# A change to a kernel

A Trainium2 kernel in raw Bass. Each change is traced through the code before it is run; then its result is given, and at the end why.

## The inputs

From the reference program:

~~~python
kernel_name = 'mk_flamingo_gated_d1_seqx_r4_f23f47'
~~~

The reference program's inputs, by name, type and shape:

~~~text
x: float32 [32, 112, 256]
ctx_1024: float32 [32, 375, 256]
g_xattn: float32 [1]
g_ffn: float32 [1]
L0_xattn_Wq: float32 [256, 256]
L0_xattn_bq: float32 [256]
L0_xattn_Wk: float32 [256, 256]
L0_xattn_bk: float32 [256]
L0_xattn_Wv: float32 [256, 256]
L0_xattn_bv: float32 [256]
L0_xattn_Wo: float32 [256, 256]
L0_xattn_bo: float32 [256]
L0_ffn_r1_w: float32 [128, 262]
L0_ffn_r1_b: float32 [128]
L0_ffn_r2_w: float32 [32, 128]
L0_ffn_w_up: float32 [32, 1024, 256]
L0_ffn_w_down: float32 [32, 256, 512]
L0_ffn_a_up: float32 [16, 256, 256]
L0_ffn_a_down: float32 [16, 256, 128]
~~~

## The kernel

This version passes the check below. Parts that the changes do not touch are left out, as marked.

~~~python
from contextlib import ExitStack
import numpy as np
import concourse.bass as bass
from concourse import mybir
F32 = mybir.dt.float32
BF16 = mybir.dt.bfloat16
I32 = mybir.dt.int32
ALU = mybir.AluOpType
ACT = mybir.ActivationFunctionType
X = mybir.AxisListType.X
NB, T, C = 32, 112, 256
NH, DH = 16, 16
WINDOW = 128
assert T <= WINDOW
GB = 4
NG = NB // GB
NT = GB * T
HU = 4
NU = NH // HU
GU = GB * NU
NE, NGRP, INTER, AINTER = 32, 16, 512, 128
HID = 128
NST = 6
TOKENS = NB * T
CAP = int(1.25 * TOKENS / NE)
HC = CAP // 2
ROW = C + NE
FIND = 8
# ... lines 29 to 46 stand in the diff
WHOLE = "counts of up to 896 are whole in 16 bits"
WARM = 12
IDLE = {7: 24, 12: 7, 14: 2}
ABOVE = float(2 << DBITS)
KE = INTER // 128
KD = KE + 1
WE_COLS = 2 * 2 * INTER + KE * C
WA_COLS = 2 * 2 * AINTER + C
SCALE = 0.05
TAB = {}
_at = 0
for _name, _n in (("ident", 128), ("cos", T), ("sin", T), ("causal", T), ("parity", 2),
                  ("rev", NE), ("chunk", 128), ("seek", PAD), ("spare", 2), ("share", 1)):
    TAB[_name] = slice(_at, _at + _n)
    _at += _n
TAB_COLS = _at
TAB_FIRST = TAB["parity"].stop
def table():
    t = np.zeros((128, TAB_COLS), np.float32)
    t[:, TAB["ident"]] = np.eye(128)
    half = DH // 2
    freq = (1.0 / 10000.0 ** (np.arange(half, dtype=np.float32) / half)).astype(np.float32)
    ang = np.arange(T, dtype=np.float32)[None, :] * freq[:, None]
    row = np.arange(128)
    t[:, TAB["cos"]] = np.cos(ang)[row % half]
    t[:, TAB["sin"]] = np.sin(ang)[row % half] * np.where(row % DH < half, -1.0, 1.0)[:, None]
    q = np.arange(T)
    t[:T, TAB["causal"]] = np.where(q[None, :] > q[:, None], -1e30, 0.0)
    t[:, TAB["rev"]] = 1 - np.arange(NE) / NE
    t[:, TAB["parity"]] = (row[:, None] // DH) % 2 == np.arange(2)[None, :]
    t[:, TAB["chunk"]] = (row[:, None] % NE) == (row[None, :] % NE)
    t[:, TAB["seek"]] = 1 + np.arange(PAD)
    t[:, TAB["share"]] = np.where(row == NST - 1, 1.0 / C, 1.0)[:, None]
    t[:, TAB["spare"]] = TOKENS + row[:, None] + HC * np.arange(2)[None, :]
    return t
STEPS_OF = [4 ** (ROUNDS - 1 - r) for r in range(ROUNDS)]
BOUND_COLS = (CANDS + 1) * ROUNDS + CANDS + 1
SRT_COLS = BOUND_COLS + 4 * ROUNDS
def search_table():
    t = np.zeros((128, SRT_COLS), np.float32)
    for r, step in enumerate(STEPS_OF):
# ... lines 88 to 90 left out
LAY = {"chunk": slice(0, 128), "before": slice(128, 256), "spread": slice(256, 256 + 128 * LISTS)}
LAY["first"] = slice(LAY["spread"].stop, LAY["spread"].stop + 1)
LAY_COLS = LAY["first"].stop
def lists_table():
    t = np.zeros((128, LAY_COLS), np.float32)
    row = np.arange(128)
    chunk = row // GE
    t[:, LAY["chunk"]] = (row[:, None] % GE) == (row[None, :] % GE)
    t[:, LAY["before"]] = t[:, LAY["chunk"]] * (chunk[:, None] < chunk[None, :])
    for g in range(LISTS):
        t[:, LAY["spread"]][:, g * 128:(g + 1) * 128] = row[:, None] == g * GE + row[None, :] % GE
# ... lines 102 to 113 stand in the diff
        eng.wait_ge(sem, value)
class Plain:
    def __init__(self, sem):
        self.sem = sem
    def __call__(self, eng):
        eng.sem_inc(self.sem, 1)
class Chain:
    def __init__(self, eng, sem):
        self.eng, self.sem, self.base, self.n = eng, sem, 0, 0
    def __call__(self, ins, then=None):
# ... lines 124 to 126 left out
        if then:
            then(self.eng)
# ... lines 129 to 131 left out
    def leave(self, trips):
        assert self.n == self.per_trip, (self.sem, self.n, self.per_trip)
        self.base, self.n = self.outer + trips * self.per_trip, 0
FRONT = [(0, "K", 0), (2, "K", 1), (3, "V", 0), (4, "X", 0), (5, "X", 1), (6, "Q", 0), (8, "Q", 1), (11, "V", 1)]
FRONT_FIRST = [(0, "K", 0), (2, "K", 1), (4, "X", 0), (5, "X", 1), (6, "Q", 0), (7, "Q", 1), (9, "V", 0), (10, "V", 1)]
# ... lines 137 to 150 left out
XF_STATS = {10: ("mean", "min"), 12: ("max", "zeros")}
SIZES = 9
LOGITS = {1: (0, 1), 3: (2, 3), 7: (4, 5), 20: (6,)}
EARLY_ROWS = (slice(0, 16), slice(16, 24), slice(24, 28))
SHIFTED, RAISED = (3, 7, 22), (4, 8, 22)
PARTS = 9
CHOOSE = {5: ((0, 0), (0, 1)), 7: ((0, 2),), 9: ((0, 3), (0, 4)), 13: ((0, 5),), 15: ((0, 6), (1, 0), (1, 1)),
          16: ((0, 7), (0, 8)), 18: ((1, 2),), 19: ((1, 3),), 20: ((1, 4),), 22: ((1, 5), (1, 6)),
          29: ((1, 7), (1, 8)), 30: tuple((2, part) for part in range(PARTS))}
HIDDEN_ROWS, HIDDEN_BANK = 11, 1
TABLES = 13
def at_step(s, lag, front, own, prev):
    found = []
    for kind, items in enumerate(KINDS):
        items = FRONT_FIRST if kind == 0 and not own else items
        for n, (when, what, j) in enumerate(items):
            when += lag
            if kind == 0:
                assert when < STEPS
# ... lines 170 to 178 left out
BS, BO, BM = (0, 1, 2, 3), 4, (5, 6, 7)
# ... lines 180 to 189 left out
def program(nc, d, ctx):
# ... lines 191 to 194 left out
    tab = sb("tab", [128, TAB_COLS])
    ident = tab[:, TAB["ident"]]
    wts = sb("wts", [T, NB, NE])
# ... lines 198 to 202 left out
    r2t = sb("r2t", [HID, NE])
    slot_row = sb("slot_row", [HC, 2, NE], I32)
    pairs = [ctx.enter_context(nc.psum_tensor(f"pair{i}", [128, 2, 512], F32)) for i in range(2)]
    banks = [pairs[i // 2][:, i % 2, :] for i in range(4)]
    banks += [ctx.enter_context(nc.psum_tensor(f"bank{i}", [128, 512], F32)) for i in range(4, 8)]
# ... lines 208 to 210 left out
    def take(parts, shape, dt=F32):
        n = int(np.prod(shape))
        words = n if dt in (F32, I32) else (n + 1) // 2
        a = arena[:, used[0]:used[0] + words]
        used[0] += words
        assert used[0] <= ARENA, used[0]
        a = a if dt == F32 else a.bitcast(dt)
        names = "abcd"[:len(shape)]
        if len(shape) > 1:
            a = a.rearrange(f"p ({' '.join(names)}) -> p {' '.join(names)}", **dict(zip(names, shape)))
        return a[0:parts]
    wq, wk, wv = (take(128, [2, C]) for _ in range(3))
    ctxt = [take(128, [2, NT]) for _ in range(2)]
    xin = take(T, [GB, C])
    xn = take(T, [GB, C])
    xnt = take(128, [2, NT])
    proj = [take(128, [NT]) for _ in range(2)]
    prot = [take(128, [NT]) for _ in range(2)]
    assert NG % 2 == 0
    qt = [take(128, [2, NT])]
    kt = [take(128, [2, NT])]
    free_early = used[0]
    qt.append(take(128, [2, NT]))
    kt.append(take(128, [2, NT]))
# ... lines 235 to 255 left out
    xft = we[1][0][:, 0:2 * NT].rearrange("p (c t) -> p c t", c=2)
    stt = we[1][0][0:NST, 2 * NT:3 * NT]
    pcos = [we[1][1][:, i * NT:(i + 1) * NT] for i in range(2)]
    warm = we[1][0][0:T, 0:NT // 2]
    size = we[1][0][0:T, 3 * NT:3 * NT + GB * C].rearrange("p (b c) -> p b c", b=GB)
    used[0] = 0
    prb, w0, w1 = (take(T, [NB, NE]) for _ in range(3))
    top8, key8 = (take(T, [NB, 8]) for _ in range(2))
    sc = take(T, [CHB, NCH, NE])
    sc_flat = sc.rearrange("p j c e -> p (j c e)")
    col = [take(T, [NB]) for _ in range(4)]
    assert used[0] <= free_early
    se = take(128, [CHB * T])
    F16 = mybir.dt.float16
    digit_bits = [take(128, [CHB * T], I32) for _ in range(DIGITS)]
    digit = [take(128, [CHB * T], F16) for _ in range(DIGITS)]
    live = [digit[0]] + [take(128, [CHB * T], F16) for _ in range(DIGITS - 1)]
    over = take(128, [CHB * T], F16)
    junk = [take(128, [CHB * T], F16) for _ in range(CANDS)]
    srt = take(128, [SRT_COLS])
    reached, scalar_cand = take(128, [CANDS + 1]), take(128, [2])
    needed = take(128, [CANDS + 1], F16)
    cnt = take(128, [4], F16)
# ... lines 279 to 288 stand in the diff
    at = [take(128, [PAD], I32).bitcast(mybir.dt.uint32) for _ in range(LISTS)]
    shift = take(128, [PAD])
    row_id = [take(128, [PAD]) for _ in range(LISTS)]
    ones = take(128, [T])
    used[0] = 0
    xr = [take(HC, [2, ROW]) for _ in range(4)]
    xet = [take(128, [2, CAP]) for _ in range(2)]
    th = [take(128, [CAP]) for _ in range(2)]
    gs = [take(128, [CAP]) for _ in range(2)]
    hh = [take(128, [KD, CAP]) for _ in range(2)]
    yt = [take(128, [2, CAP]) for _ in range(2)]
    yr = [take(HC, [2, C]) for _ in range(2)]
    fill = hpre[0:HC, 0:2 * ROW].rearrange("p (s c) -> p s c", s=2)
    zero = hpre[0:HC, 0:2 * C].rearrange("p (s c) -> p s c", s=2)
# ... lines 303 to 339 left out
    def attention_done(eng):
        for s, v in GV.items():
# ... lines 342 to 354 left out
    def keep_warm(times, weights, data, bank=BS[0]):
        for _ in range(times):
            nc.tensor.matmul(banks[bank][0:T, 0:NT], weights, data, start=True, stop=True)
# ... lines 358 to 363 left out
    def load_expert(e, j):
        for i in range(PIECES):
            cols = slice(i * PIECE, (i + 1) * PIECE)
# ... lines 367 to 376 left out
    s_counted, s_base, s_placed, s_found = sem("chosen_counted"), sem("bases"), sem("row_ids"), sem("rows_found")
    s_slot, s_wake = sem("slot_rows"), sem("search_nearly_done")
    s_lay, s_live, s_regrouped, s_bound, s_spread = (sem(n) for n in (
        "lists_tables_in", "last_digits_ready", "digits_regrouped", "bounds_found", "bounds_spread"))
    s_second, s_based = sem("second_scores_kept"), sem("second_bases_kept")
# ... lines 382 to 385 left out
    assert EARLY_ROWS[-1].stop == EARLY
    LATE = slice(EARLY, NB)
    def bound_at(r):
        at = r * (CANDS + 1) + CANDS
        return srt[:, at:at + 1]
    def ahead(r, first, n):
        at = BOUND_COLS + 4 * r + first
        return srt[:, at:at + n]
    def routing_scalar(act):
# ... lines 395 to 399 left out
        for h in range(2):
            act.wait_ge(s_set, h + 1)
            nc.scalar.copy(se[:, h * GB * T:(h + 1) * GB * T], banks[2 + h][:, 0:GB * T]).then_inc(s_kept, 1)
        for k in range(DIGITS):
            for r in range(ROUNDS):
                act.wait_ge(s_cand, (ROUNDS + 1) * k + r + 1)
                signal(act, nc.scalar.activation(scalar_cand, ahead(r, 0, 2),
                                                 ACT.Identity, bias=bound_at(r)), s_sc, ROUNDS * k + r + 1)
                with nc.allow_low_precision(reason=WHOLE):
                    nc.scalar.activation(junk[2], live[k], ACT.Sign, bias=scalar_cand[:, 0:1], accum_out=cnt[:, 2:3])
# ... lines 410 to 416 stand in the diff
            at = start + (b - rows.start) * NE
            last = nc.tensor.matmul(banks[bank][0:T, at:at + NE], hpre[:, b * T:(b + 1) * T], r2t[:],
                                    start=True, stop=True)
        last.then_inc(s_lg, 1)
    def routing_tensor(pe):
        attention_done(pe)
        logits(pe, LATE, BS[0])
        for j in range(CHB):
            if j % GB == 0:
                pe.wait_ge(s_scr, j // GB + 1)
            last = nc.tensor.transpose(banks[2 + j // GB][:, (j % GB) * T:(j % GB + 1) * T],
                                       sc_flat[:, j * 128:(j + 1) * 128], ident[0:T, 0:T])
            if j % GB == GB - 1:
                last.then_inc(s_set, 1)
        pe.wait_ge(s_cand, 1)
# ... lines 432 to 443 stand in the diff
            nc.tensor.matmul(banks[4][:, 1:2], half, cnt[:, 3:4], start=False, stop=True).then_inc(s_tot, 1)
            pe.wait_ge(s_cand, r // ROUNDS * (ROUNDS + 1) + r % ROUNDS + 2)
        pe.wait_ge(s_bound, 1)
        for g in range(LISTS):
            last = nc.tensor.matmul(banks[5][:, 2 * g:2 * g + 2], lay[:, LAY["spread"]][:, g * 128:(g + 1) * 128], bound,
# ... lines 449 to 461 stand in the diff
        nc.tensor.matmul(out, lay[:, LAY["chunk"]], counts[:, g, 0:2], start=False, stop=True).then_inc(s_base, 1)
    over_b = lambda a, n: a.unsqueeze(1).to_broadcast([T, n, NE])
    over_e = lambda a: a.unsqueeze(2).to_broadcast([T, a.shape[1], NE])
    def shift_logits(dve, link, rows, bank, count, start=0):
        n = rows.stop - rows.start
        dve.wait_ge(s_lg, count)
        lg = banks[bank][0:T, start:start + n * NE].rearrange("p (b e) -> p b e", e=NE)
        link(nc.vector.tensor_reduce(col[0][:, rows], lg, X, ALU.max))
        link(nc.vector.tensor_tensor(w0[:, rows, :], lg, over_e(col[0][:, rows]), ALU.subtract))
        dve.sem_inc(s_sub, 1)
    def choose(dve, link, rows, part, count):
# ... lines 473 to 476 left out
        if part == 0:
            dve.wait_ge(s_e, count)
            link(nc.vector.tensor_reduce(c[1], u, X, ALU.add))
            link(nc.vector.reciprocal(c[2], c[1]))
        elif part == 1:
            link(nc.vector.tensor_tensor(p, u, over_e(c[2]), ALU.mult))
        elif part in (2, 6):
            values, out = (prb, top8) if part == 2 else (w0, key8)
# ... lines 485 to 487 left out
        elif part == 3:
            link(nc.vector.tensor_tensor(v, p, second(top8), ALU.subtract))
        elif part == 4:
            link(nc.vector.scalar_tensor_tensor(u, v, 0.0, over_b(tab[0:T, TAB["rev"]], n), ALU.is_ge, ALU.mult))
        elif part == 5:
            link(nc.vector.scalar_tensor_tensor(u, v, 0.0, u, ALU.is_gt, ALU.add))
        elif part == 7:
            link(nc.vector.tensor_tensor(v, u, second(key8), ALU.is_ge))
        elif part == 8:
            for b in range(rows.start, rows.stop, min(n, CHB)):
                at = slice(b, b + min(n, CHB))
                first = b % CHB
                last = nc.vector.tensor_tensor(sc[:, first:first + min(n, CHB), b // CHB, :], prb[:, at, :], w1[:, at, :],
                                               ALU.mult)
            link(last)
    def token_weights(link, part):
        if part == 0:
            link(nc.vector.tensor_tensor(col[0], top8[:, :, 0], top8[:, :, 1], ALU.add))
        elif part == 1:
            link(nc.vector.reciprocal(col[3], col[0]))
        elif part == 2:
            link(nc.vector.tensor_scalar(col[3], col[3], gates[0:T, 2:3], None, ALU.mult))
        else:
            chunk = part - 3
            at = slice(chunk * CHB, (chunk + 1) * CHB)
            nc.vector.tensor_tensor(wts[:, at, :], sc[:, :, chunk, :], over_e(col[3][:, at]), ALU.mult).then_inc(s_wts, 1)
    def routing_vector(dve, link):
        attention_done(dve)
        nc.vector.memset(counts[:, :, 0], 0.0)
        for j, n in enumerate((CAP, CAP - NCH * TAKEN // 2, 2 * CAP - TOKENS, -1)):
            nc.vector.memset(needed[:, j:j + 1], -n / NCH)
        nc.vector.tensor_copy(same, tab[:, TAB["chunk"]])
        nc.vector.tensor_scalar(half, tab[:, TAB["chunk"]], 0.5, None, ALU.mult)
        for g in range(LISTS):
            nc.vector.tensor_copy(place[g][:, LT:], tab[:, TAB["seek"]])
        link(nc.vector.tensor_scalar(shift, tab[:, TAB["seek"]], -1.0, None, ALU.add))
        shift_logits(dve, link, LATE, BS[0], NG)
        for part in range(PARTS):
            choose(dve, link, LATE, part, len(EARLY_ROWS) + 1)
        dve.sem_inc(s_scr, 1)
        def take_digit(k, h):
            half_of = slice(h * GB * T, (h + 1) * GB * T)
            shift = DBITS * (DIGITS - 1 - k)
            link(nc.vector.tensor_scalar(digit_bits[k][:, half_of], se.bitcast(I32)[:, half_of], shift, (1 << DBITS) - 1,
                                         ALU.logical_shift_right, ALU.bitwise_and))
        def to_float(k, h):
            half_of = slice(h * GB * T, (h + 1) * GB * T)
            link(nc.vector.tensor_scalar(digit[k][:, half_of], digit_bits[k][:, half_of], 1.0, None, ALU.add))
        def beside(n):
            if n < 4 * (DIGITS - 1):
# ... lines 538 to 542 left out
            else:
                token_weights(link, n - 4 * (DIGITS - 1))
# ... lines 545 to 549 left out
        for k in range(DIGITS):
            if k:
                top = found[:, k - 1:k]
                nc.vector.tensor_scalar(over, live[k - 1], top, ABOVE, ALU.is_gt, ALU.mult)
                link(nc.vector.scalar_tensor_tensor(live[k], live[k - 1], top, digit[k], ALU.is_equal, ALU.mult))
                link(nc.vector.tensor_tensor(live[k], live[k], over, ALU.add))
                if k == DIGITS - 1:
                    dve.sem_inc(s_live, 1)
            link(nc.vector.memset(bound_at(0), -1.0))
            dve.sem_inc(s_cand, 1)
            for r in range(ROUNDS):
                for j, n in ((0, CHB * T), (1, KEPT)):
                    with nc.allow_low_precision(reason=WHOLE):
                        last = nc.vector.scalar_tensor_tensor(junk[j][:, 0:n], live[k][:, 0:n],
                                                              bound_at(r),
                                                              ahead(r, 2 + j, 1).to_broadcast([128, n]), ALU.add, ALU.is_ge,
                                                              accum_out=cnt[:, j:j + 1])
# ... lines 567 to 569 left out
                signal(dve, nc.vector.scalar_tensor_tensor(reached, banks[4][:, 0:CANDS + 1], 0.0,
                                                           srt[:, r * (CANDS + 1):(r + 1) * (CANDS + 1)],
                                                           ALU.is_ge, ALU.mult, accum_out=bound_at(r + 1)),
                       s_cand, (ROUNDS + 1) * k + r + 2)
            link(nc.vector.tensor_scalar(found[:, k:k + 1], bound_at(ROUNDS), -1.0, None, ALU.mult))
        link(nc.vector.tensor_reduce(low, found, X, ALU.add))
        link(nc.vector.tensor_scalar(low, low, DIGITS + 0.5, 2 * ABOVE, ALU.is_lt, ALU.mult))
        nc.vector.tensor_copy(bound[:, 0:1], found[:, DIGITS - 1:DIGITS])
        link(nc.vector.tensor_tensor(bound[:, 1:2], found[:, DIGITS - 1:DIGITS], low, ALU.add))
        dve.sem_inc(s_bound, 1)
# ... lines 580 to 586 stand in the diff
                link(last)
                list_rows(dve, link, 0, slice(0, HALF))
            elif (i + 1) * FIND == HALF + 2 * FIND:
                list_slots(dve, 0, 0, banks[5][0:HC, 0:GE]).then_inc(s_slot, 1)
            elif i == FINDS - 1 - WAKE:
                link(last)
                dve.sem_inc(s_wake, 1)
        link(last)
# ... lines 595 to 614 stand in the diff
    def list_rows(dve, link, g, some):
        row = row_id[g][:, some]
        link(nc.vector.scalar_tensor_tensor(row, at[g][:, some], lay[:, LAY["first"]], shift[:, some], ALU.add, ALU.subtract))
# ... lines 618 to 624 stand in the diff
        "xet_ready", "rows_turned", "up_done", "tanh_ready", "hidden_ready", "down_done", "yt_ready",
        "y_turned", "y_ready"))
    s_gs = sem("gated")
    LAST = NE - 4
    def experts_sync(sp):
        with nc.sync.Fori(0, NE // 4 - 1) as i:
            for j in range(4):
                sp.wait_ge(s_yt, 4 * i + j + 1)
                load_expert(4 * i + j + 4, j)
                if j % 2 == 1:
                    load_adapter(2 * i + j // 2 + 2, j // 2)
    def experts_pool(pool):
# ... lines 637 to 642 left out
        def add(e):
# ... lines 644 to 647 left out
            for h in range(2):
                if e == NE - 1 and h == 1:
                    pool.wait_ge(s_yr, NE + 1)
                nc.gpsimd.indirect_dma_start(d["out"], bass.IndirectOffsetOnAxis(
                    ap=slot_row[:, h, e:e + 1], axis=0), yr[e % 2][:, h, :], None,
                    compute_op=ALU.add).then_inc(s_added, 16)
        for h in range(2):
            pool.wait_ge(s_slot, h + 1)
            for e in range(4):
# ... lines 657 to 664 stand in the diff
        pool.wait_ge(s_added, 32 * NE)
    def experts_scalar(act):
        def rows_turned(e, j):
            act.wait_ge(s_xrt, e + 1)
            nc.scalar.copy(xet[j % 2].rearrange("p c t -> p (c t)"), banks[4][:, 0:2 * CAP]).then_inc(s_xet, 1)
        def expert(e, j, last):
            for k in range(KD):
                n, m = KD * e + k, KD * j + k
                act.wait_ge(s_up, n + 1)
# ... lines 674 to 679 left out
            nc.scalar.copy(yt[j % 2].rearrange("p o t -> p (o t)"), banks[5][:, 0:2 * CAP]).then_inc(s_yts, 1)
        rows_turned(0, 0)
        for j in range(4):
            expert(j, j, False)
        with nc.scalar.Fori(1, NE // 4 - 1) as i:
            for j in range(4):
                expert(4 * i + j, j, False)
        for j in range(4):
            expert(NE - 4 + j, j, j == 3)
    def experts_vector(dve, link):
        def turned(e, j, halves=False):
            dve.wait_ge(s_yw, e + 1)
            wait(dve, s_added, 32 * (e - 1))
            for h in range(2):
                last = nc.vector.tensor_scalar(yr[j % 2][:, h, :], banks[7][0:HC, h * C:(h + 1) * C],
                                               xr[j][:, h, bass.ds(C + e, 1)], None, ALU.mult)
                if halves or h == 1:
                    last.then_inc(s_yr, 1)
        def expert(e, j, first, listing=False):
            for k in range(KD):
                if k == 1 and not first:
                    turned(e - 1, (j - 1) % 4)
                n, m = KD * e + k, KD * j + k
                dve.wait_ge(s_th, n + 1)
                signal(dve, nc.vector.scalar_tensor_tensor(gs[m % 2], th[m % 2], 1.0, banks[m % 4][:, 0:CAP],
                                                           ALU.add, ALU.mult), s_gs, n + 1)
                if k == 0:
                    wait(dve, s_yt, e - 1)
                if k < KE:
                    nc.vector.tensor_tensor(hh[j % 2][:, k, :], gs[m % 2], banks[m % 4][:, CAP:2 * CAP],
                                            ALU.mult).then_inc(s_hh, 1)
                else:
# ... lines 712 to 729 stand in the diff
        turned(NE - 1, 3, True)
    def experts_tensor(pe):
        def turn_rows(e, j, loads):
            pe.wait_ge(s_xr[j], 32 * loads)
            wait(pe, s_xet, e)
            for c in range(2):
                for h in range(2):
                    last = nc.tensor.transpose(banks[4][:, c * CAP + h * HC:c * CAP + (h + 1) * HC],
                                               xr[j][:, h, c * 128:(c + 1) * 128], ident[0:HC, 0:HC])
            last.then_inc(s_xrt, 1)
        def up(e, j, k):
            n, m = KD * e + k, KD * j + k
            wait(pe, s_hh, n - 3)
            w, width, at = (we[j // 2][j % 2], INTER, k * 128) if k < KE else (wa[j // 2], AINTER, 0)
            for part in range(2):
                for c in range(2):
                    col0 = c * 2 * width + part * width + at
                    last = nc.tensor.matmul(banks[m % 4][:, part * CAP:(part + 1) * CAP], w[:, col0:col0 + 128],
# ... lines 748 to 757 left out
            if k == KD - 1:
                last.then_inc(s_yt, 1)
        def turn_back(e, j):
            pe.wait_ge(s_yts, e + 1)
            wait(pe, s_yr, e)
            if isinstance(e, int) and e == 0:
                pe.wait_ge(s_based, 1)
            for h in range(2):
                for o in range(2):
# ... lines 767 to 775 stand in the diff
                pe.wait_ge(s_xet, e + 1)
                for k in range(KD):
                    up(e, j, k)
                    if k == 0 and not (first and j == 0):
                        turn_back(e - 1, (j - 1) % 4)
                    if k >= 2:
                        down(e, j, k - 2)
                if j < 3:
                    turn_rows(e + 1, j + 1, loads)
                elif not last_four:
                    turn_rows(e + 1, 0, loads + 1)
                down(e, j, KD - 2)
# ... lines 788 to 802 stand in the diff
        turn_back(NE - 1, 3)
    @block.sync
    def _(sp):
        nc.sync.dma_start(ctxt[0], d["ctx"][0]).then_inc(s_ctx[0], 16)
        nc.sync.dma_start(xin, x_rows[:, 0:GB, :]).then_inc(s_xin, 16)
        nc.sync.dma_start(wq, d["wq"]).then_inc(s_wq, 16)
        for dst, name in ((wv, "wv"), (wo, "wo"), (r1t, "r1t"), (r1s, "r1s"), (r1b, "r1b"), (r2t[:], "r2t")):
            nc.sync.dma_start(dst, d[name]).then_inc(s_const, 16)
        def fill_slots():
            sp.wait_ge(s_filled, 1)
            nc.sync.dma_start(d["rows"][TOKENS:TOKENS + CAP, :].rearrange("(s p) c -> p s c", p=HC),
                              fill).then_inc(s_fo, 16)
            nc.sync.dma_start(d["out"][TOKENS:TOKENS + CAP, :].rearrange("(s p) c -> p s c", p=HC),
# ... lines 816 to 839 left out
        sp.sem_inc(s_xfc, 1)
# ... lines 841 to 843 left out
        nc.sync.dma_start(lay, d["lists"]).then_inc(s_lay, 16)
        nc.sync.dma_start(regroup, d["regroup"]).then_inc(s_lay, 16)
        load_pair(1, 1)
        sp.wait_ge(s_wts, NCH)
        nc.sync.dma_start(t_rows[:, :, C:C + NE], wts[:]).then_inc(s_wout, 16)
        experts_sync(sp)
    @block.gpsimd
    def _(pool):
        link = Chain(pool, s_pool)
        nc.gpsimd.memset(hpre[0:HC, 0:2 * ROW], 0.0).then_inc(s_filled, 1)
        nc.gpsimd.memset(half_pow[:, 0:4], -0.5)
        link(nc.gpsimd.memset(half_pow[:, 4:8], 0.5))
        def ln1_rstd(n):
            wait(pool, s_mv1, n + 1)
            plain(pool)
            link(nc.gpsimd.tensor_scalar(tmp4, mv1[:, :, 1], 1e-5, None, ALU.add))
            signal(pool, nc.gpsimd.tensor_tensor(rs1, tmp4, half_pow[:, 0:4], ALU.pow), s_rs1, n + 1)
        def add_bias(n, par):
# ... lines 862 to 865 left out
            for b in range(GB):
                last = nc.gpsimd.tensor_tensor(x1[par][:, b, :], xin[:, b, :], gbo, ALU.add)
            signal(pool, last, s_xb, n + 1)
        def rope(n, par, z):
            wait(pool, s_rot, 4 * n + z + 1)
            link(nc.gpsimd.tensor_tensor(prot[z % 2].rearrange("p (b t) -> p b t", b=GB),
                                         prot[z % 2].rearrange("p (b t) -> p b t", b=GB),
                                         tab[:, TAB["sin"]].unsqueeze(1).to_broadcast([128, GB, T]), ALU.mult))
# ... lines 874 to 879 left out
            signal(pool, nc.gpsimd.tensor_tensor(dst, pcos[z % 2], prot[z % 2], ALU.add), s_rope, 4 * n + z + 1)
        def spread(n, par, b):
# ... lines 882 to 884 left out
            signal(pool, nc.gpsimd.tensor_tensor(
                kz[b % 2], kt[par][:, :, b * T:(b + 1) * T].unsqueeze(2).to_broadcast([128, 2, 2, T]),
                tab[:, TAB["parity"]].unsqueeze(1).unsqueeze(3).to_broadcast([128, 2, 2, T]),
                ALU.mult), s_kz, GB * n + b + 1)
        def ln2_rstd(r):
            wait(pool, s_ln2, r + 1)
            plain(pool)
            link(nc.gpsimd.tensor_scalar(tmp4, mv2[:, :, 1], 1e-5, None, ALU.add))
            signal(pool, nc.gpsimd.tensor_tensor(rs2, tmp4, half_pow[:, 0:4], ALU.pow), s_rs2, r + 1)
        def router_stats(r):
            wait(pool, s_mean, r + 1)
            plain(pool)
            link(nc.gpsimd.tensor_scalar(tmp4, mv3[:, :, 1], float(C) / (C - 1), None, ALU.mult))
            link(nc.gpsimd.tensor_tensor(st[:, :, 1], tmp4, half_pow[:, 4:8], ALU.pow))
            link(nc.gpsimd.tensor_tensor(tmp4, mv3[:, :, 0], mv3[:, :, 0], ALU.mult))
            link(nc.gpsimd.tensor_tensor(tmp4, tmp4, mv3[:, :, 1], ALU.add), plain)
            link(nc.gpsimd.tensor_scalar(tmp4, tmp4, float(C), None, ALU.mult))
# ... lines 902 to 932 left out
    def _(act):
# ... lines 934 to 936 left out
        nc.scalar.dma_start(tab[:, 0:TAB_FIRST], d["table"][:, 0:TAB_FIRST]).then_inc(s_tab, 16)
        nc.scalar.dma_start(gbo, d["bo"].partition_broadcast(T)).then_inc(s_bo, 16)
        nc.scalar.dma_start(bvb, d["bv"].partition_broadcast(T)).then_inc(s_const, 16)
        nc.scalar.dma_start(tab[:, TAB_FIRST:], d["table"][:, TAB_FIRST:]).then_inc(s_const, 16)
# ... lines 941 to 943 left out
        def item(q, par, kind, what, j, n, first, tail):
            src = banks[BM[n % 3 if first else kind]]
# ... lines 946 to 948 left out
            if what == "X":
                if j == 0:
                    wait(act, s_proj, 4 * q)
                nc.scalar.copy(xnt[:, :, 2 * j * T:2 * (j + 1) * T],
                               src[:, 0:4 * T].rearrange("p (c t) -> p c t", c=2)).then_inc(s_xnt, 1)
                act.wait_ge(s_xnt, 2 * q + j + 1)
                act.sem_inc(s_mf[kind], 1)
            elif what in "KQ":
                z = j + (2 if what == "Q" else 0)
                wait(act, s_rot, 4 * q + z - 1)
                nc.scalar.activation(proj[z % 2], src[:, 0:NT], ACT.Identity, bias=bqk[:, z:z + 1],
                                     scale=1.0 if z < 2 else DH ** -0.5).then_inc(s_proj, 1)
                act.wait_ge(s_proj, 4 * q + z + 1)
                act.sem_inc(s_mf[kind], 1)
            elif what == "T":
                nc.scalar.copy(xft[:, :, 2 * j * T:2 * (j + 1) * T],
                               src[:, 0:4 * T].rearrange("p (c t) -> p c t", c=2)).then_inc(s_xft, 1)
                act.wait_ge(s_xft, 3 * q + j + 1)
                act.sem_inc(s_mf[kind], 1)
            elif what == "S":
                nc.scalar.activation(stt, src[0:NST, 0:NT], ACT.Copy,
                                     scale=tab[0:NST, TAB["share"]]).then_inc(s_xft, 1)
                act.wait_ge(s_xft, 3 * q + 3)
                act.sem_inc(s_mf[kind], 1)
            elif what == "H":
                act.wait_ge(s_fo, 16 * 2)
                nc.scalar.activation(hpre[:, bass.ds(q * NT, NT)], src[:, 0:NT], ACT.Gelu,
# ... lines 976 to 978 left out
        def items(g, par, s, front, own, prev, early):
            for kind, back, what, j, n in at_step(s, 0, front, own, prev):
                if what not in "VO" and (what in "XTS" and s % 2 == 0) == early and not (own and (what, j) == ("K", 0)):
                    item(g - back, (par + back) % 2, kind, what, j, n, front and not own, not front and not own)
            for kind, back, what, j, n in at_step(s, 1, front, own, prev) if own and early else ():
                if (what, j) == ("K", 0):
                    item(g - back, (par + back) % 2, kind, what, j, n, False, False)
        def group(g, par, front, own, prev, _=1):
            for s in range(STEPS):
                for back, u in unit_at(s, TURN, own, prev):
                    if u % 2 == 1:
                        wait(act, s_ptr, GU * (g - back) + u + 1)
                        wait(act, s_pv, GU // 2 * (g - back) + u // 2 - 1)
                        nc.scalar.copy(prt[u % 4].rearrange("p a b -> p (a b)"),
                                       banks[BS[u % 4]][0:T, 0:HU * T]).then_inc(s_pte[1], 1)
                items(g, par, s, front, own, prev, True)
                if own:
# ... lines 996 to 1000 left out
                    for j in range(HU):
                        h = head_of(k, j)
                        last = nc.scalar.activation(pr[s % 2][:, j, :], banks[BS[s % 4]][0:T, j * T:(j + 1) * T],
                                                    ACT.Exp, bias=nmx[s // 2 % 2][:, s % 2, j:j + 1],
                                                    accum_out=den[b % 2][:, h:h + 1])
                    last.then_inc(s_exp, 1)
                for back, u in unit_at(s, DENOM, own, prev):
                    if u % NU == 0:
                        wait(act, s_rden, GB * (g - back) + u // NU + 1)
                        nc.scalar.copy(rdenx.rearrange("p (h d) -> p h d", h=NH),
                                       rden.unsqueeze(2).to_broadcast([T, NH, DH])).then_inc(s_rdx, 1)
                for back, u in unit_at(s, SUMS, own, prev):
                    if u % NU == 0:
                        wait(act, s_rt, GB * (g - back) + u // NU + 1)
                        wait(act, s_att, GB * (g - back) + u // NU)
                        nc.scalar.copy(rdent.rearrange("p c t -> p (c t)"),
                                       banks[BO][:, 2 * T:4 * T]).then_inc(s_rdent, 1)
                items(g, par, s, front, own, prev, False)
# ... lines 1019 to 1023 left out
                if not front and step in RAISED:
                    h = RAISED.index(step)
# ... lines 1026 to 1034 left out
    def _(dve):
        link = Chain(dve, s_dve)
# ... lines 1037 to 1039 left out
        def ln1_stats(n):
# ... lines 1041 to 1048 left out
            dve.sem_inc(s_mv1, 1)
        def ln1_apply(n):
            wait(dve, s_rs1, n + 1)
            wait(dve, s_xnt, 2 * n)
            for b in range(GB):
                last = nc.vector.tensor_scalar(xn[:, b, :], xin[:, b, :], mv1[:, b, 0:1], rs1[:, b:b + 1],
                                               ALU.subtract, ALU.mult)
            signal(dve, last, s_xn, n + 1)
        def rotate(n, z):
# ... lines 1058 to 1062 left out
            nc.vector.tensor_tensor(pcos[z % 2].rearrange("p (b t) -> p b t", b=GB),
                                    proj[z % 2].rearrange("p (b t) -> p b t", b=GB),
                                    tab[:, TAB["cos"]].unsqueeze(1).to_broadcast([128, GB, T]),
                                    ALU.mult).then_inc(s_rot, 1)
        def rotate_all(z):
# ... lines 1068 to 1072 left out
            each = lambda name: tab[:, TAB[name]].unsqueeze(1).to_broadcast([128, GB, T])
            link(nc.vector.tensor_tensor(by_batch(pcos[z % 2]), by_batch(proj[z % 2]), each("cos"), ALU.mult))
            dve.sem_inc(s_rot, 1)
            link(nc.vector.tensor_tensor(by_batch(prot[z % 2]), by_batch(prot[z % 2]), each("sin"), ALU.mult))
            nc.vector.tensor_tensor(qt[0][:, z - 2, :], pcos[z % 2], prot[z % 2], ALU.add).then_inc(s_rope, 1)
        def values(q, par, j, kind, n, bank):
            wait(dve, s_m[kind], len(KINDS[kind]) * q + n + 1)
            wait(dve, s_pv, GU // 2 * (q - 1))
            for b in range(2):
                last = nc.vector.tensor_tensor(
                    vx[par][:, (2 * j + b) * (NH // 2):(2 * j + b + 1) * (NH // 2), 0:4:3, :],
                    bank[0:T, b * C:(b + 1) * C].rearrange("p (h two d) -> p h two d", two=2, d=DH),
                    bvb.rearrange("p (h two d) -> p h two d", two=2, d=DH), ALU.add)
            last.then_inc(s_v, 1)
            dve.wait_ge(s_v, 2 * q + j + 1)
            dve.sem_inc(s_mf[kind], 1)
        def residual(q, par, b, kind, n):
            wait(dve, s_m[kind], len(KINDS[kind]) * q + n + 1)
            wait(dve, s_xb, q + 1)
            signal(dve, nc.vector.scalar_tensor_tensor(x1[par][:, b, :], banks[BM[kind]][0:T, 0:C], gates[0:T, 0:1],
                                                       x1[par][:, b, :], ALU.mult, ALU.add),
                   s_x1, GB * q + b + 1)
            dve.sem_inc(s_mf[kind], 1)
        def residual_stats(q, par, b):
# ... lines 1097 to 1103 left out
            if b == GB - 1:
                link(nc.vector.bn_stats(bns[:, b, :], x1[par][:, b, :]), plain)
                link(nc.vector.bn_aggr(mv2[:, b, :], bns[:, b, :]))
                dve.sem_inc(s_ln2, 1)
        def ln2_apply(r, par):
            wait(dve, s_rs2, r + 1)
            wait(dve, s_xfc, 1 + 16 * r)
            for b in range(GB):
                last = nc.vector.tensor_scalar(xf[:, b, :], x1[par][:, b, :], mv2[:, b, 0:1], rs2[:, b:b + 1],
                                               ALU.subtract, ALU.mult)
            signal(dve, last, s_ln2a, r + 1)
        def xf_stats(r, part):
            if part == "mean":
# ... lines 1117 to 1122 left out
                dve.sem_inc(s_mean, 1)
                nc.vector.tensor_copy(st[:, :, 0], mv3[:, :, 0])
            elif part == "min":
                link(nc.vector.tensor_reduce(st[:, :, 2], xf, X, ALU.min))
            elif part == "max":
                link(nc.vector.tensor_reduce(st[:, :, 3], xf, X, ALU.max))
                dve.sem_inc(s_mv3, 1)
            else:
                wait(dve, s_size, r + 1)
                for b in range(GB):
                    last = nc.vector.tensor_scalar(size[:, b, :], size[:, b, :], 1e-6, None, ALU.is_lt, ALU.add,
                                                   accum_out=st[:, b, 5:6])
                last.then_inc(s_zc, 1)
        def group(g, par, front, own, prev, _=1):
            for s in range(STEPS):
# ... lines 1138 to 1141 left out
                for back, u in unit_at(s, ATT, own, prev):
                    if u % NU == 0:
                        wait(dve, s_rdent, GB * (g - back) + u // NU + 1)
                        wait(dve, s_pv, GU // 2 * (g - back) + (u + NU) // 2)
                        nc.vector.tensor_tensor(attt.rearrange("p c t -> p (c t)"), banks[BO][:, 0:2 * T],
                                                rdent.rearrange("p c t -> p (c t)"), ALU.mult).then_inc(s_att, 1)
# ... lines 1148 to 1174 left out
                for part in XF_STATS.get(s, ()) if prev else ():
                    xf_stats(g - 1, part)
                rotates = ROTATE if own else ROTATE_FIRST
                if front and s in rotates:
                    z = rotates.index(s)
# ... lines 1180 to 1189 left out
                if not front and step in SHIFTED:
                    h = SHIFTED.index(step)
                    rows = EARLY_ROWS[h]
                    shift_logits(dve, link, rows, BM[0], rows.stop // GB, rows.start // GB % GB * GB * NE)
                if not front:
                    for h, part in CHOOSE.get(step, ()):
                        choose(dve, link, EARLY_ROWS[h], part, h + 1)
                    if not own and s == STEPS - 1:
                        dve.sem_inc(s_scr, 1)
        dve.wait_ge(s_gate, 1)
        nc.vector.tensor_scalar(gates[:, 2:3], gates[:, 1:2], 0.5, None, ALU.mult).then_inc(s_setup, 1)
        dve.wait_ge(s_bqk, 16)
        nc.vector.tensor_scalar(bqk[:, 2:4], bqk[:, 2:4], DH ** -0.5, None, ALU.mult).then_inc(s_gate, 1)
        ln1_stats(0)
        dve.wait_ge(s_tab, 16)
        nc.vector.tensor_copy(identb, tab[0:T, TAB["ident"]][:, 0:T]).then_inc(s_setup, 1)
        nc.vector.tensor_copy(causalb, tab[0:T, TAB["causal"]]).then_inc(s_setup, 1)
        dve.wait_ge(s_bo, 16)
        nc.vector.tensor_scalar(gbo, gbo, gates[0:T, 0:1], None, ALU.mult).then_inc(s_gate, 1)
# ... lines 1209 to 1212 left out
    def _(pe):
        def hidden_rows(out):
            for c in range(2):
                nc.tensor.matmul(out[:, 0:NT], r1t[:, c, :], xft[:, c, :], start=(c == 0), stop=False)
        def item(q, par, loads, kind, what, j, n, first, tail, between):
            out = banks[BM[n % 3 if first else kind]]
            wait(pe, s_mf[kind], n - 2 if first else FIRST[kind] + len(KINDS[kind]) * q + n)
# ... lines 1220 to 1229 left out
            elif what in "KQ":
                if what == "K":
                    pe.wait_ge(s_ctx[par], 16 * loads)
# ... lines 1233 to 1243 left out
            elif what == "V":
                pe.wait_ge(s_ctx[par], 16 * loads)
# ... lines 1246 to 1265 left out
        def scores(g, par, s):
# ... lines 1267 to 1312 left out
        def sums(g, own, prev, s):
# ... lines 1314 to 1324 left out
        def group(g, par, front, own, prev, loads=1):
# ... lines 1326 to 1364 left out
        pe.sem_inc(s_mf[2], FIRST[2])
# ... lines 1366 to 1368 left out
def kernel(**inputs):
# ... lines 1370 to 1399 left out
    d["rows"] = nc.dram_tensor("rows", (TOKENS + CAP, ROW), F32).ap()
# ... lines 1401 to 1403 left out
~~~

## The check

Each version is built for the chip and then run in the instruction-level simulator with its race detector on. The run must end, and the outputs must be finite and agree with the reference within bounds. A version can fail by a data race, a semaphore race, a deadlock, NaN or inf, wrong values, a read of memory that it has not written, or a refusal by the build. The simulator fills memory that was never written with NaN and refuses most reads of bytes that still belong to an earlier tile.

## Change 1, to the kernel above

~~~diff
--- before.py
+++ after.py
@@ -29,18 +29,26 @@
 FINDS = -(-CAP // FIND)
 PAD = FIND * FINDS
 HALF = PAD // 2
-WAKE = 6
+WAKE = 8
 assert HALF % FIND == 0 and HC <= HALF
 NCH, CHB = 4, NB // 4
-GE = 16
+GE = 8
 LAST_ROUNDS = (11, 12)
 LISTS = NE // GE
 LCH = 128 // GE
 LB = NB // LCH
 LT = LB * T
-BESIDE = (1, 2, 3)
-LISTED = 8
-assert FINDS < len(BESIDE) * LISTED and LISTS == 2 and LISTED % 4 == 0
+LIST_BANKS = (3, 6, 7, 7)
+LIST_STEPS = {1: [(e, k) for e in range(4) for k in range(5)]}
+BASES_AT, PLACED_AT = {}, {4: 1}
+for _g in range(2, LISTS):
+    _e = 8 * _g - 12
+    LIST_STEPS[_g] = [(_e, 2)] + [(_e + 1, k) for k in (1, 2, 3)] + [(e, k) for e in range(_e + 2, _e + 8) for k in (1, 2, 3, 4)]
+    BASES_AT[_e + 1], PLACED_AT[_e + 8] = _g, _g
+LISTED = max(PLACED_AT)
+RANKS = 4
+LIST_AT = {at: (g, n + (RANKS if g == 1 else 0)) for g, steps in LIST_STEPS.items() for n, at in enumerate(steps)}
+assert all(len(steps) + (RANKS if g == 1 else 0) > RANKS + FINDS for g, steps in LIST_STEPS.items()) and LISTED % 4 == 0
 DIGITS, DBITS, ROUNDS, CANDS = 3, 10, 5, 3
 TAKEN = 320
 KEPT = CHB * T - TAKEN
@@ -102,12 +110,13 @@
     t[:, LAY["first"]] = (chunk * LT - TOKENS)[:, None]
     return t
 def regroup_table():
-    t = np.zeros((128, LISTS, 2, 128), np.float16)
+    of = LCH // NCH
+    t = np.zeros((128, LISTS, of, 128), np.float16)
     row = np.arange(128)
     for g in range(LISTS):
-        for h in range(2):
+        for h in range(of):
             chunk, expert = row // GE, g * GE + row % GE
-            t[:, g, h] = (row[:, None] == chunk // 2 * NE + expert) & (chunk % 2 == h)
+            t[:, g, h] = (row[:, None] == chunk // of * NE + expert) & (chunk % of == h)
     return t
 def wait(eng, sem, value):
     if not (isinstance(value, int) and value <= 0):
@@ -279,10 +288,10 @@
     same, half = take(128, [128], F16), take(128, [128], F16)
     found = take(128, [DIGITS])
     lay = take(128, [LAY_COLS])
-    regroup = take(128, [LISTS, 2, 128], F16)
+    regroup = take(128, [LISTS, LCH // NCH, 128], F16)
     bound, low = take(128, [2]), take(128, [1])
     bound_of = take(128, [LISTS, 2])
-    kept = take(128, [LT], F16)
+    kept = take(128, [LISTS - 1, LT], F16)
     gt, eq, pg, pe_ = (take(128, [LT], BF16) for _ in range(4))
     counts, bases = take(128, [LISTS, 3]), take(128, [LISTS, 2])
     place = [take(128, [LT + PAD], BF16) for _ in range(LISTS)]
@@ -410,7 +419,8 @@
                     nc.scalar.activation(over[:, KEPT:], live[k][:, KEPT:], ACT.Sign, bias=scalar_cand[:, 1:2],
                                          accum_out=cnt[:, 3:4]).then_inc(s_cnt, 1)
         act.wait_ge(s_regrouped, 2)
-        nc.scalar.copy(kept, banks[7][:, 0:LT]).then_inc(s_second, 1)
+        for g in range(1, LISTS):
+            nc.scalar.copy(kept[:, g - 1, :], list_bank(g)).then_inc(s_second, 1)
     def logits(pe, rows, bank, start=0):
         for b in range(rows.start, rows.stop):
             pe.wait_ge(s_mf[2], FIRST[2] + len(ROUTE) * (b // GB + 1))
@@ -432,12 +442,14 @@
         for r in range(DIGITS * ROUNDS):
             nc.tensor.matmul(banks[4][:, 0:CANDS + 1], same, needed, start=True, stop=False)
             if r in LAST_ROUNDS:
-                g = LAST_ROUNDS.index(r)
                 pe.wait_ge(s_lay, 16 * 2)
                 pe.wait_ge(s_live, 1)
-                for h in range(2):
-                    last = nc.tensor.matmul(banks[6 + g][:, 0:LT], regroup[:, g, h, :],
-                                            live[DIGITS - 1][:, h * LT:(h + 1) * LT], start=(h == 0), stop=(h == 1))
+                n = LISTS // len(LAST_ROUNDS)
+                first = n * LAST_ROUNDS.index(r)
+                for g in range(first, first + n):
+                    for h in range(LCH // NCH):
+                        last = nc.tensor.matmul(list_bank(g), regroup[:, g, h, :], live[DIGITS - 1][:, h * LT:(h + 1) * LT],
+                                                start=(h == 0), stop=((h + 1) * NCH == LCH))
                 last.then_inc(s_regrouped, 1)
             pe.wait_ge(s_cnt, 2 * r + 2)
             nc.tensor.matmul(banks[4][:, 0:CANDS], same, cnt[:, 0:CANDS], start=False, stop=False)
@@ -449,13 +461,17 @@
                                     start=True, stop=True)
         last.then_inc(s_spread, 1)
         list_bases(pe, 0, banks[5][:, 16:18])
+        pe.wait_ge(s_second, LISTS - 1)
         for h in range(2):
             if h == 1:
                 pe.wait_ge(s_wake, 1)
-                keep_warm(4, ident[0:T, 0:T], tab[0:T, 0:NT])
+                keep_warm(3, ident[0:T, 0:T], tab[0:T, 0:NT])
             pe.wait_ge(s_found, h + 1)
             nc.tensor.matmul(banks[5 + h][0:HC, 0:GE], row_id[0][:, h * HC:(h + 1) * HC],
                              lay[:, LAY["chunk"]][:, 0:GE], start=True, stop=True).then_inc(s_placed, 1)
+    def list_bank(g):
+        start = LT * sum(bank == LIST_BANKS[g] for bank in LIST_BANKS[:g])
+        return banks[LIST_BANKS[g]][:, start:start + LT]
     def list_bases(pe, g, out):
         pe.wait_ge(s_counted, g + 1)
         nc.tensor.matmul(out, lay[:, LAY["before"]], counts[:, g, 1:3], start=True, stop=False)
@@ -580,7 +596,8 @@
         dve.wait_ge(s_regrouped, 2)
         dve.wait_ge(s_spread, 1)
         link(nc.vector.tensor_copy(bound_of.rearrange("p g k -> p (g k)"), banks[5][:, 0:2 * LISTS]))
-        list_ranks(dve, link, 0, banks[6][:, 0:LT], banks[5][:, 16:18])
+        for part in range(RANKS):
+            list_part(dve, link, 0, part, list_bank(0), banks[5][:, 16:18])
         for i in range(FINDS):
             last = find(0, i)
             if (i + 1) * FIND == HALF:
@@ -595,20 +612,32 @@
         list_rows(dve, link, 0, slice(HALF, PAD))
         list_slots(dve, 0, 1, banks[6][0:HC, 0:GE]).then_inc(s_slot, 1)
         dve.wait_ge(s_second, 1)
-        list_ranks(dve, link, 1, kept, banks[7][:, 0:2], s_based)
-    def list_ranks(dve, link, g, scores, sums, then=None):
-        nc.vector.tensor_scalar(gt, scores, bound_of[:, g, 0:1], None, ALU.is_gt, ALU.add, accum_out=counts[:, g, 1:2])
-        link(nc.vector.tensor_scalar(eq, scores, bound_of[:, g, 1:2], None, ALU.is_equal, ALU.add, accum_out=counts[:, g, 2:3]))
-        dve.sem_inc(s_counted, 1)
-        dve.wait_ge(s_base, g + 1)
-        link(nc.vector.tensor_copy(bases[:, g, :], sums))
-        if then:
-            dve.sem_inc(then, 1)
-        nc.vector.tensor_tensor_scan(pg, gt, gt, bases[:, g, 0:1], ALU.add, ALU.max)
-        link(nc.vector.tensor_tensor_scan(pe_, eq, eq, bases[:, g, 1:2], ALU.add, ALU.max))
-        nc.vector.tensor_tensor(pg, pg, gt, ALU.mult)
-        link(nc.vector.tensor_tensor(pe_, pe_, eq, ALU.mult))
-        link(nc.vector.tensor_tensor(place[g][:, 0:LT], pg, pe_, ALU.add))
+        for part in range(RANKS):
+            list_part(dve, link, 1, part, kept[:, 0, :], banks[7][:, 0:2])
+    def list_part(dve, link, g, part, digits=None, sums=None):
+        if part == 0:
+            nc.vector.tensor_scalar(gt, digits, bound_of[:, g, 0:1], None, ALU.is_gt, ALU.add, accum_out=counts[:, g, 1:2])
+            link(nc.vector.tensor_scalar(eq, digits, bound_of[:, g, 1:2], None, ALU.is_equal, ALU.add,
+                                         accum_out=counts[:, g, 2:3]))
+            dve.sem_inc(s_counted, 1)
+        elif part == 1:
+            dve.wait_ge(s_base, g + 1)
+            link(nc.vector.tensor_copy(bases[:, g, :], sums))
+            if g == 1:
+                dve.sem_inc(s_based, 1)
+            nc.vector.tensor_tensor_scan(pg, gt, gt, bases[:, g, 0:1], ALU.add, ALU.max)
+        elif part == 2:
+            link(nc.vector.tensor_tensor_scan(pe_, eq, eq, bases[:, g, 1:2], ALU.add, ALU.max))
+        elif part == 3:
+            nc.vector.tensor_tensor(pg, pg, gt, ALU.mult)
+            link(nc.vector.tensor_tensor(pe_, pe_, eq, ALU.mult))
+            link(nc.vector.tensor_tensor(place[g][:, 0:LT], pg, pe_, ALU.add))
+        elif part < RANKS + FINDS - 1:
+            find(g, part - RANKS)
+        elif part == RANKS + FINDS - 1:
+            link(find(g, FINDS - 1))
+        elif part == RANKS + FINDS:
+            list_rows(dve, link, g, slice(0, PAD))
     def find(g, i):
         end = LT + (i + 1) * FIND
         return nc.vector.max_index(at[g][:, i * FIND:(i + 1) * FIND], place[g][:, end - FIND:end], place[g][:, 0:end])
@@ -618,7 +647,7 @@
         link(nc.vector.scalar_tensor_tensor(row, at[g][:, some], float(LT), row, ALU.is_lt, ALU.mult))
         dve.sem_inc(s_found, 1)
     def list_slots(dve, g, h, rows):
-        dve.wait_ge(s_placed, h + 1 if g == 0 else 4)
+        dve.wait_ge(s_placed, h + 1 if g == 0 else 2 * g + 2)
         return nc.vector.tensor_scalar(slot_row[:, h, g * GE:(g + 1) * GE], rows, tab[0:HC, TAB["spare"]][:, h:h + 1], None,
                                        ALU.add)
     s_xet, s_xrt, s_up, s_th, s_hh, s_yt, s_yts, s_yw, s_yr = (sem(n) for n in (
@@ -657,8 +686,8 @@
                 fetch(e, h)
         for e in range(NE):
             add(e)
-            if e + 4 == GE:
-                pool.wait_ge(s_slot, 3)
+            if (e + 4) % GE == 0:
+                pool.wait_ge(s_slot, 2 + (e + 4) // GE)
             if e + 4 < NE:
                 fetch(e + 4, 0)
                 fetch(e + 4, 1)
@@ -712,18 +741,18 @@
                     nc.vector.scalar_tensor_tensor(hh[j % 2][:, k, :], gs[m % 2], SCALE,
                                                    banks[m % 4][:, CAP:2 * CAP], ALU.mult,
                                                    ALU.mult).then_inc(s_hh, 1)
-                if listing and k in BESIDE:
-                    i = len(BESIDE) * e + BESIDE.index(k)
-                    if i < FINDS - 1:
-                        find(1, i)
-                    elif i == FINDS - 1:
-                        link(find(1, i))
-                    elif i == FINDS:
-                        list_rows(dve, link, 1, slice(0, PAD))
+                if listing and (e, k) in LIST_AT:
+                    g, part = LIST_AT[e, k]
+                    list_part(dve, link, g, part, kept[:, g - 1, :], banks[6][:, 64:66])
+        def second_slots(e):
+            if e in PLACED_AT:
+                g = PLACED_AT[e]
+                list_slots(dve, g, 0, banks[6][0:HC, 0:GE])
+                list_slots(dve, g, 1, banks[6][0:HC, GE:2 * GE]).then_inc(s_slot, 1)
         for e in range(LISTED):
+            second_slots(e)
             expert(e, e % 4, e == 0, True)
-        list_slots(dve, 1, 0, banks[6][0:HC, 0:GE])
-        list_slots(dve, 1, 1, banks[6][0:HC, GE:2 * GE]).then_inc(s_slot, 1)
+        second_slots(LISTED)
         with nc.vector.Fori(LISTED // 4, NE // 4) as i:
             for j in range(4):
                 expert(4 * i + j, j, False)
@@ -767,9 +796,21 @@
                     last = nc.tensor.transpose(banks[7][0:HC, h * C + o * 128:h * C + (o + 1) * 128],
                                                yt[j % 2][:, o, h * HC:(h + 1) * HC], ident)
             last.then_inc(s_yw, 1)
-        def four(i, loads, first, last_four):
+        def place(e):
+            if e in BASES_AT:
+                pe.wait_ge(s_slot, 1 + BASES_AT[e])
+                list_bases(pe, BASES_AT[e], banks[6][:, 64:66])
+            if e in PLACED_AT:
+                g = PLACED_AT[e]
+                pe.wait_ge(s_found, 2 + g)
+                for h in range(2):
+                    nc.tensor.matmul(banks[6][0:HC, h * GE:(h + 1) * GE], row_id[g][:, h * HC:(h + 1) * HC],
+                                     lay[:, LAY["chunk"]][:, 0:GE], start=True, stop=True).then_inc(s_placed, 1)
+        def four(i, loads, first, last_four, listing=False):
             for j in range(4):
                 e = 4 * i + j
+                if listing:
+                    place(e)
                 pe.wait_ge(w_sem[j], 16 * PIECES * loads)
                 if j % 2 == 0:
                     pe.wait_ge(a_sem[j // 2], 16 * loads)
@@ -788,15 +829,11 @@
                 down(e, j, KD - 1)
         pe.wait_ge(s_slot, 2)
         keep_warm(3, ident[0:T, 0:T], tab[0:T, 0:NT])
-        pe.wait_ge(s_second, 1)
         list_bases(pe, 1, banks[7][:, 0:2])
         turn_rows(0, 0, 1)
         for i in range(LISTED // 4):
-            four(i, i + 1, i == 0, False)
-        pe.wait_ge(s_found, 3)
-        for h in range(2):
-            nc.tensor.matmul(banks[6][0:HC, h * GE:(h + 1) * GE], row_id[1][:, h * HC:(h + 1) * HC],
-                             lay[:, LAY["chunk"]][:, 0:GE], start=True, stop=True).then_inc(s_placed, 1)
+            four(i, i + 1, i == 0, False, True)
+        place(LISTED)
         with nc.tensor.Fori(LISTED // 4, NE // 4 - 1) as i:
             four(i, i + 1, False, False)
         four(NE // 4 - 1, NE // 4, False, True)
~~~

### Trace

1. Hunks in order.
 - Constants: `WAKE` 6 to 8, `GE` 16 to 8, `LISTED` 8 to 20, new `LIST_BANKS`, `LIST_STEPS`, `BASES_AT`, `PLACED_AT`, `RANKS`, `LIST_AT`.
 - `regroup_table`: four slices per list.
 - Tiles: `regroup` and `kept` change shape; `lay`, `place`, `at` and `row_id` follow `LISTS`.
 - ACT: three copies into `kept`, each raising `s_second`.
 - PE routing: regrouping into `list_bank(g)`, `pe.wait_ge(s_second, LISTS - 1)`, `keep_warm(3, ...)`.
 - DVE routing: `list_ranks` split into `list_part`; `list_slots` waits `2 * g + 2`.
 - Pool: wait on `s_slot` at every multiple of `GE`.
 - DVE experts: `LIST_AT` steps and `second_slots`.
 - PE experts: `place(e)` on bank 6; tail block removed.

2. Constants by hand. CAP = 140, HC = 70, FINDS = 18, PAD = 144, HALF = 72. LISTS = 4, LCH = 16, LB = 2, LT = 224. List 1 has 20 steps plus RANKS = 24 > 22. List 2 has `_e` = 4: (4,2), (5,1..3), then e 6..11 with k 1..4, 28 steps. List 3 has `_e` = 12, the same shape. BASES_AT = {5: 2, 13: 3}, PLACED_AT = {4: 1, 12: 2, 20: 3}, LISTED = 20, and 20 % 4 = 0. The asserts hold. With WAKE = 8 the wake falls at i = 9, between i = 8 (first half) and i = 10 (first slots), so no branch hides another.

3. Regrouping. `of` = 4, and 4 * 224 = 896 = CHB * T columns of `live`. Chunk 13 takes source rows 3 * 32 + expert and slice h = 1, which are batches 26 and 27; this matches LB = 2. `lists_table` uses the same `row // GE`. Values and layout agree.

4. PSUM banks. Lists 0..3 go to bank 3 [0:224], bank 6 [0:224], bank 7 [0:224] and bank 7 [224:448]. Does list 3's `start=True` damage list 2 in bank 7? The Trainium skill's PSUM page says it clears bits over the bank, not data, and list 2's four matmuls are already issued, with PE matmuls in program order. No damage. Bank 3 last held transposed scores; `s_live` follows digits built from `se`, which is the copy out of that bank. The experts' next write to bank 3 comes after `pe.wait_ge(s_slot, 2)`, after DVE read list 0. It closes.

5. Bank 6 is written by the second half of list 0's placement, and bank 7 by list 1's bases. `pe.wait_ge(s_second, LISTS - 1)` waits for all three copies before both, so the removed later wait on `s_second` is covered.

6. Does DVE read `kept[:, 1, :]` having waited only for `s_second` 1? Its earlier `dve.wait_ge(s_placed, ...)` is met by a matmul that PE issued after `s_second` 3. The order is carried through PE.

7. Arena. Experts use words 0..6408: xr 2304, xet 560, th 280, gs 280, hh 1400, yt 560, yr 1024. `lay` begins near word 12537, so the list tiles do not meet the expert tiles. List tiles grow by about 1422 words (5.7 KB) to a top near 17289. `ARENA` and the attention tiles are left out, so the total cannot be formed.

8. List 1 beside experts. (0,0) is part 4. Part 21 falls at (3,2) with `link(find(g, FINDS - 1))`, part 22 at (3,3) raises `s_found` to 3, and part 23 matches no branch. PE `place(4)` waits `s_found` 3 and raises `s_placed` to 4; DVE `second_slots(4)` waits 2 * 1 + 2 = 4 and raises `s_slot` to 3. Neither needs anything from expert 4.

9. List 2. DVE (4,2) raises `s_counted` to 3. PE `place(5)` waits `s_slot` 3, then `s_counted` 3, after all of expert 4's up products were issued, so DVE can reach (4,2). DVE (5,1) waits `s_base` 3. Finds start at (6,1), the rows at (10,3) raise `s_found` to 4, and `place(12)` waits 4. `second_slots(12)` waits `s_placed` 6 and raises `s_slot` to 4. List 3 repeats this: `place(13)` waits `s_slot` 4, `place(20)` waits `s_found` 5, and `second_slots(20)` after the loop waits `s_placed` 8 and raises `s_slot` to 5. Bank 6 columns 64:66 and 0:16 are used in turn under these waits.

10. Do `gt`, `eq`, `pg` and `pe_` survive being shared between lists and split over steps? The reads of one list end with the linked write of `place[g]` in part 3; the next list's part 0 is issued later on the same chained engine. The unlinked `pg` scan of part 1 precedes the linked scan of part 2 and is read in part 3. It closes.

11. Pool side. The loop is `for e in range(NE): add(e)`, then `if (e + 4) % GE == 0: pool.wait_ge(s_slot, 2 + (e + 4) // GE)`, outside `if e + 4 < NE`. By hand:
 - e = 4: 8 % 8 = 0, waits 3, met by `second_slots(4)`.
 - e = 12: waits 4, met by `second_slots(12)`.
 - e = 20: waits 5, met by `second_slots(LISTED)`.
 - e = 28: 32 % 8 = 0, waits 2 + 4 = 6.

12. Can `s_slot` reach 6? Its increments are the two `list_slots(dve, 0, h, ...)` with `.then_inc(s_slot, 1)` and one per key of PLACED_AT, which are 4, 12 and 20. That makes 5. `second_slots` is called for e 0..19 and once with 20, each key once. The old condition `e + 4 == GE` fired only at e = 12, for the value 3. Nothing printed supplies a sixth.

13. Consequence. Pool stops after `add(28)`, with 29 experts added, so `s_added` stays at 32 * 29 = 928. DVE `turned(30)` needs 32 * 29 and passes; `turned(31)` needs 32 * 30 = 960, which needs `add(29)`, behind the blocked wait. DVE stops there, and Pool's final `pool.wait_ge(s_added, 32 * NE)` is never reached.

14. Weighing. Bank reuse, `kept`, the steps of lists 1 to 3 and the PE/DVE handshakes close on printed lines. The arena total stays unseen, a possible build refusal. The wait for `s_slot` 6 at e = 28 is certain on every schedule, since only 5 increments exist. The forecast is a hang near the end of the expert loop.

Verdict before the run: it deadlocks (chance of passing: 3 in 100).

### Result

The version deadlocked.

~~~text
DeadlockException: Deadlock detected!
simulate(): machine quiescent with 7 timeline(s) still parked — deadlock:
  The program has branches, so an instruction said to be still to come may never run.
  Core 0: PL is stuck at I-1326 (EventSemaphore, just before kernel.py:680): slot_rows (Sem180) is 5 and must be >= 6. Everything found on this core that adds to it has run; DVE I-4807 (TensorScalarPtr, kernel.py:651) is the last in program order.
  Core 0: SP is stuck at I-8513 (EventSemaphore): barrier_Pool_Activation_PE_DVE_SP_release (Sem97) is 0 and must be >= 1. PL I-8516 (EventSemaphore) would add 4, but comes 21 instructions after I-1326, where PL is stuck.
  Core 0: ACT is stuck at I-8507 (EventSemaphore, just after kernel.py:709): barrier_Pool_Activation_PE_DVE_SP_release (Sem97) is 0 and must be >= 1. PL I-8516 (EventSemaphore) would add 4, but comes 21 instructions after I-1326, where PL is stuck.
  Core 0: PE is stuck at I-8509 (EventSemaphore, just after kernel.py:796): barrier_Pool_Activation_PE_DVE_SP_release (Sem97) is 0 and must be >= 1. PL I-8516 (EventSemaphore) would add 4, but comes 21 instructions after I-1326, where PL is stuck.
  Core 0: DVE is stuck at I-5033 (TensorScalarPtr, kernel.py:723): rows_added (Sem167) is 928 and must be >= 960. PL I-1331 (DMACopy, kernel.py:680) would add 16, but comes 3 instructions after I-1326, where PL is stuck; 5 more instructions would add to it.
~~~

## Trying a fix

Steps 11 and 12 found it: `PL` is stuck with `slot_rows` at 5 needing 6, the wait at e = 28 where (e + 4) % GE == 0 though no list starts at expert 32. DVE's 928 against 960 follows. The repair must wait only when a further fetch exists.

~~~diff
--- before.py
+++ after.py
@@ -687,5 +687,5 @@
         for e in range(NE):
             add(e)
-            if (e + 4) % GE == 0:
+            if e + 4 < NE and (e + 4) % GE == 0:
                 pool.wait_ge(s_slot, 2 + (e + 4) // GE)
             if e + 4 < NE:
~~~

With the bound, Pool waits for 3, 4 and 5 only, at e = 4, 12 and 20, and the five increments cover them. After `add(28)` the loop goes on to `add(31)`, so `s_added` reaches 32 * NE. The build and all three later lists already ran up to that point without a reported race. What remains is a race or a wrong value in the last experts or in the final comparison, which the hang hid; the traced bank and tile orders make that unlikely. Chance of passing: 85 in 100.

The patched version passed the check.

The run confirms that the wait at e = 28 was the fault and that nothing behind it breaks the check; a chip run was not made. The patch cures the fault: it adds no order and gives up no overlap and no part of the change. "Pool waits for 3, 4 and 5 only" holds inside this loop; before it, `pool.wait_ge(s_slot, h + 1)` also waits for 1 and 2. No other printed place needs mending.

## Why change 1 failed

The rule, from the code and the message, is that a wait above the total of all increments never ends. Before the change, `if e + 4 == GE` with `GE = 16` fired once, at e = 12, for a value that list 1's slots supplied. A chip would hang too (not run); the Trainium skill's page on debugging hangs names unsatisfiable semaphore waits as a cause of hangs.

The trace in hindsight. The forecast before the run was right, and by the true cause. Steps 11 and 12 decided it and hold; step 13 foretold the DVE stop in `turned(31)`. Recounted and confirmed: the arena top 17289 and growth 1422 words, list 2's rows at (10,3), list 1's part 22 at (3,3).

Step 7 rested on the left-out `ARENA`; since the program was built and ran, the space suffices. The patched version differs from the failing one in this condition alone, so its pass also bears out, in the simulator, the bank reuse of steps 4 and 5 and the handshakes of steps 8 to 10.

To carry over. When a wait that fired once is turned into a periodic one by a modulo test, list every trip on which it fires, the last included, and compare the highest value asked for with the sum of all increments.
